# A change to a kernel

A Trainium2 kernel in raw Bass for eight cores. Each change is traced through the code before it is run; then its result is given, and at the end why.

## The inputs

From the reference program:

~~~python
kernel_name = 'mk_macaron_d2_jaxref_r8_d034b1'
~~~

The reference program's inputs, by name, type and shape, before any split over the cores:

~~~text
L0_attn_x: float32 [8, 256, 128]
L0_attn_Wqkv: float32 [384, 128]
L0_attn_Wproj: float32 [128, 128]
L0_attn_bproj: float32 [128]
L0_ffn_norm_g: float32 [128]
L0_ffn_norm_b: float32 [128]
L0_ffn_slot_g: float32 [128]
L0_ffn_slot_b: float32 [128]
L0_ffn_scale: float32 [1]
L0_ffn_slot_embeds: float32 [16, 64, 128]
L0_ffn_Wg: float32 [16, 128, 256]
L0_ffn_bg: float32 [16, 256]
L0_ffn_Wu: float32 [16, 128, 256]
L0_ffn_bu: float32 [16, 256]
L0_ffn_Wd: float32 [16, 256, 128]
L0_ffn_bd: float32 [16, 128]
L1_attn_Wq: float32 [128, 128]
L1_attn_Wk: float32 [128, 128]
L1_attn_Wv: float32 [128, 128]
L1_attn_Wo: float32 [128, 128]
L1_attn_bo: float32 [128]
L1_attn_proj: float32 [16, 32, 8]
L1_ffn_w1_w: float32 [512, 128]
L1_ffn_w1_s: float32 [512]
L1_ffn_w2_w: float32 [512, 128]
L1_ffn_w2_s: float32 [512]
L1_ffn_h1_w: float32 [512, 512]
L1_ffn_h1_s: float32 [512]
L1_ffn_h2_w: float32 [512, 512]
L1_ffn_h2_s: float32 [512]
L1_ffn_w3_w: float32 [128, 512]
L1_ffn_w3_s: float32 [128]
~~~

## The kernel

This version passes the check below. Parts that the changes do not touch are left out, as marked.

~~~python
from contextlib import ExitStack
import concourse.bass as bass
import concourse.mybir as mybir
import numpy as np
ALU = mybir.AluOpType
ACT = mybir.ActivationFunctionType
F32 = mybir.dt.float32
F32R = mybir.dt.float32r
BF16 = mybir.dt.bfloat16
I32 = mybir.dt.int32
U16 = mybir.dt.uint16
AX_X = mybir.AxisListType.X
AX_XY = mybir.AxisListType.XY
P = 128
CORES, SEQ, D = 8, 256, 128
PER = SEQ // P
EXPERTS, SLOTS, FE = 16, 64, 256
NSLOT = EXPERTS * SLOTS
ST = NSLOT // P
# ... lines 20 to 25 left out
HEADS, HD = 16, 8
FEAT = 32
HF = HEADS * FEAT
FG = HF // P
HG = HEADS // FG
QK_BANKS = (0, 1)
X_BANK = {"la": (6, 7), "f0": (0, 1), "fa": (4, 5)}
NORM_BANK = (3, 0)
KEY_ORDER = (1, 0)
PHI_BANK = ((0, 1), (4, 5))
VA = HG * HD + HG
HID = 512
HK = HID // P
# ... lines 39 to 43 left out
ATT_EPS = 1e-6
QK_SCALE = HD ** -0.5
MIXTURE_TILES = 14592
SLOT_BANK = ((2, 6), (3, 7))
DISP_BANK = (4, 5, 6, 4)
SUM_BANK = (7, 5, 7, 5)
ROWS_BY = ("PPAA", "VVAA")
# ... lines 51 to 57 stand in the diff
MOE_TOTALS = dict(
    LN_TOTALS, zt0=1, zt1=1, affine=1, z_full=1, logits=BANKS_L, max_s=BANKS_L, exp=ST, rz=1, disp_turned=BANKS_L,
    disp_a=BANKS_L // 2, disp_b=BANKS_L // 2, slots=BANKS_L, slots_t=BANKS_L, max_part=PER, max_turned=1, negmax_n=1, shifted=BANKS_L,
    comb=BANKS_L, gate_up=ST, biased=ST, gelu=ST // 2, hmid=ST // 2, hturned=ST, hmid_t=ST, down=ST // 2, eout=ST // 2, combined=PER, zcol=PER)
# ... lines 62 to 64 left out
TOTALS = {"m1": MOE_TOTALS, "f1": FFN_TOTALS}
# ... lines 66 to 78 left out
def build(nc, ins, out):
    with ExitStack() as ctx:
        def sb(name, shape, dtype=F32, scope=ctx):
            return scope.enter_context(nc.sbuf_tensor(name, shape, dtype))
        sems = {}
        def sem(name):
            stage, _, what = name.partition("_")
            if stage in ("m0", "m1", "f0", "f1") and what != "x":
                name = f"{stage[0]}_{what}"
            if name not in sems:
                sems[name] = ctx.enter_context(nc.semaphore(name))
            return sems[name]
# ... lines 91 to 93 left out
        def reached(name, value):
            return sem(name), value + earlier(name)
# ... lines 96 to 102 left out
        x = first[:, 0:TOKENS].rearrange("p (i d) -> p i d", i=PER)
        early = first[:, TOKENS:]
# ... lines 105 to 110 stand in the diff
        z = {st: sb(f"z_{st}", [P, PER, D]) for st in STAGES}
        bn = {st: sb(f"bn_{st}", [P, PER, 6]) for st in STAGES}
        mom = {st: sb(f"mom_{st}", [P, PER, 2]) for st in STAGES}
        var = {st: sb(f"var_{st}", [P, PER]) for st in STAGES}
        rstd = {st: sb(f"rstd_{st}", [P, PER]) for st in STAGES}
        x_bias = sb("x_bias", [P, 2, PER, D])
        w3_half = sb("w3_half", [P, D])
        den_rows = sb("den_rows", [1, P + D + HEADS])
        qk_feat = sb("qk_feat", [P, 2, HF])
# ... lines 120 to 134 left out
        disp_t = sb("disp_t", [P, ST, SEQ], F32, moe)
        disp = sb("disp", [P, BANKS_L, PER, 2 * P], F32, moe)
        comb = sb("comb", [P, ST, SEQ], F32, moe)
# ... lines 138 to 140 left out
        max_part = sb("max_part", [P, SEQ], F32, moe)
# ... lines 142 to 145 left out
        eout = sb("eout", [P, ST, D + 2], F32, moe)
        zcol = sb("zcol", [P, PER], F32, moe)
# ... lines 148 to 156 stand in the diff
        la_o = sb("la_o", [P, PER, D], F32, la)
# ... lines 158 to 164 stand in the diff
        fa_phi = sb("fa_phi", [P, 4, HF], F32, fav)
        fa_phit = sb("fa_phit", [P, PER, FG, P], F32, fav)
        fa_v = sb("fa_v", [P, PER, FG, VA], F32, fav)
        fa_eps = sb("fa_eps", [P, P], F32, fav)
        fa_kv = sb("fa_kv", [P, FG, VA], F32, fav)
        fa_den = sb("fa_den", [P, PER, HEADS], F32, fav)
        fa_o = sb("fa_o", [P, PER, D], F32, fav)
        fa_ot = sb("fa_ot", [P, SEQ], F32, fav)
        fav.close()
# ... lines 174 to 188 left out
        ps = ctx.enter_context(nc.psum_tensor("ps", [P, 8, 512], F32))
        block = ctx.enter_context(nc.Block())
        def half(i):
            return slice(i * P, i * P + P)
        def lt(name):
            return late[:, LATE[name]]
# ... lines 195 to 202 left out
        SH = ST // 2
# ... lines 204 to 206 left out
        def _(sp):
# ... lines 208 to 214 left out
            sp.dma_start(late[:], ins["late"]).then_inc(sem("ld_late"), 16)
# ... lines 216 to 221 left out
        def _(pool):
            def reciprocal_deviation(st):
                for i in range(PER):
                    pool.wait_ge(*reached(f"{st}_var", i + 1))
                    pool.tensor_tensor(rstd[st][:, i:i + 1], var[st][:, i:i + 1], half_power[:, 0:1], ALU.pow).then_inc(sem(f"{st}_rstd"), 1)
# ... lines 227 to 238 left out
                    pool.wait_ge(sem("ld_late"), 16)
# ... lines 240 to 257 left out
            pool.tensor_tensor(rstd["m0"][:], var["m0"][:], half_power[:, 0:PER], ALU.pow).then_inc(sem("m0_rstd"), PER)
# ... lines 259 to 261 left out
            pool.wait_ge(sem("ld_late"), 16)
# ... lines 263 to 273 left out
            rows = fa_phi[:, 0, :].rearrange("p (h m) -> p h m", m=FEAT)
# ... lines 275 to 277 left out
        def _(pe):
            def turn(dst, src):
                return pe.transpose(dst, src, ident)
# ... lines 281 to 289 left out
            def turn_tokens(st, banks):
                for i in range(PER):
                    pe.wait_ge(*reached(f"{st}_z", i + 1))
                    turn(ps[:, banks[i], 0:P], z[st][:, i, :])\
                        .then_inc(sem(f"{st}_zturned"), 1)
            def turn_slot_rows(h):
                for j in range(SH):
                    who = ROWS_BY[h][j]
                    pe.wait_ge(sem(f"slot_norm{who}{h}"), ROWS_BY[h][:j + 1].count(who))
                    mm = turn(ps[:, SLOT_BANK[h][j // 2], half(j % 2)], slot_rows[:, h * SH + j, :])
                    if j % 2:
                        mm.then_inc(sem("slot_turned"), 1)
            def moe_tensor(st):
# ... lines 303 to 317 left out
                for k in range(BANKS_L):
# ... lines 319 to 323 left out
                        pe.wait_ge(sem("qk_feat"), k + 1)
                    for h in range(2):
                        t = 2 * k + h
                        mm = pe.matmul(ps[:, k, h * SEQ:h * SEQ + SEQ], slot_t[:, half(t)], zt[:],
# ... lines 328 to 331 left out
                def turn_dispatch(k):
# ... lines 333 to 335 left out
                    for i in range(PER):
                        for h in range(2):
                            mm = turn(ps[:, DISP_BANK[k], i * SEQ + h * P:i * SEQ + h * P + P], disp_t[:, 2 * k + h, half(i)])
                    mm.then_inc(sem(f"{st}_disp_turned"), 1)
                def slots(k):
# ... lines 341 to 345 left out
                    for i in range(PER):
                        mm = pe.matmul(ps[:, SUM_BANK[k], 0:2 * P], z_full[:, i, :], disp[:, k, i, :], start=i == 0, stop=i == PER - 1)
# ... lines 348 to 356 left out
                for i in range(PER):
                    mm = turn(ps[:, 6, half(i)], max_part[:, half(i)])
                mm.then_inc(sem(f"{st}_max_turned"), 1)
                slots(3)
                def shift():
# ... lines 362 to 364 left out
                    for k in range(BANKS_L):
                        for i in range(PER):
                            mm = pe.matmul(ps[:, k, :].rearrange("p (h i n) -> p i h n", h=2, i=PER)[:, i],
# ... lines 368 to 370 left out
                        mm.then_inc(sem(f"{st}_shifted"), 1)
                def gate_and_up(t):
# ... lines 373 to 378 left out
                    for e in range(2):
                        mm = pe.matmul(ps[e * SLOTS:e * SLOTS + SLOTS, 4 + t % HALF_T, :], slots_t[:, t * P + e * SLOTS:t * P + e * SLOTS + SLOTS],
                                       w_up[:, t, e * 2 * FE:e * 2 * FE + 2 * FE], start=True, stop=True)
                    mm.then_inc(sem(f"{st}_gate_up"), 1)
                def turn_hidden(t):
# ... lines 384 to 388 left out
                    for f in range(2):
                        mm = turn(ps[:, t % HALF_T, half(f)], hmid[:, t, half(f)])
                    mm.then_inc(sem(f"{st}_hturned"), 1)
                def down(t):
# ... lines 393 to 402 left out
                    for f in range(2):
                        for e in range(2):
                            rows = slice(e * SLOTS, e * SLOTS + SLOTS)
                            at = e * 2 * D + f * D
                            mm = pe.matmul(ps[rows, bank, half(t % 2)], hmid_t[:, t, f * P + e * SLOTS:f * P + e * SLOTS + SLOTS],
                                           w_down[:, t, at:at + D], start=f == 0, stop=f == 1, skip_group_check=True)
                    if t % 2:
                        mm.then_inc(sem(f"{st}_down"), 1)
                def combine(t, i):
                    pe.wait_ge(*reached(f"{st}_eout", t // 2 + 1))
                    mm = pe.matmul(ps[:, 6 + i, 0:D + 1], comb[:, t, half(i)], eout[:, t, 0:D + 1], start=t == 0, stop=t == ST - 1)
                    if t == ST - 1:
                        mm.then_inc(sem(f"{st}_combined"), 1)
# ... lines 416 to 421 left out
                for t in range(HALF_T):
                    down(t)
# ... lines 424 to 430 stand in the diff
                for t in range(HALF_T, ST):
                    down(t)
                for pair in ((4, 5), (6, 7)):
                    for i in range(PER):
                        for t in pair:
                            combine(t, i)
# ... lines 437 to 462 stand in the diff
                features_of(0)
                pe.wait_ge(sem(f"{st}_qfeat"), 1)
                pe.wait_ge(sem(f"{st}_kv"), 2)
                for i in range(PER):
                    pe.matmul(ps[:, 4 + i, 0:D + HEADS], la_feat[:, 1, half(i)], la_kv[:], start=False, stop=True, skip_group_check=True)\
                        .then_inc(sem(f"{st}_sums"), 1)
                keep_clock(1, WARM["la_sums"])
# ... lines 470 to 472 left out
                for i in range(PER):
                    pe.wait_ge(sem(f"{st}_o"), i + 1)
                    turn(ps[:, 2 + i, 0:P], la_o[:, i, :]).then_inc(sem(f"{st}_oturned"), 1)
                for i in range(PER):
                    pe.wait_ge(sem(f"{st}_ot"), i + 1)
                    pe.matmul(ps[:, X_BANK[st][i], 0:D], la_ot[:, half(i)], lt("wproj"), start=False, stop=True, skip_group_check=True)\
                        .then_inc(sem(f"{st}_projected"), 1)
                features_of(1)
                keep_clock(2, WARM[st])
            def ffn_tensor(st):
                def network(exact):
# ... lines 484 to 494 left out
                    for layer in range(2):
# ... lines 496 to 500 left out
                        for k, name in first + ((1, "lo"), (2, "hi"), (2, "lo")):
# ... lines 502 to 506 left out
                            if st == "f0" and layer == 1 and name == "hi" and k in (1, 2):
                                pe.wait_ge(*reached(f"{st}_whole1", k))
                                residual(st, k - 1, x[:, k - 1, :])
                        pe.wait_ge(*reached(f"{st}_hi{layer}", HK))
                        pe.wait_ge(*reached(f"{st}_lo{layer}", HK))
                        for o in range(HK):
# ... lines 513 to 518 stand in the diff
                with pe.If(any_low != 0):
                    network(False)
# ... lines 521 to 527 stand in the diff
                        mm = pe.matmul(ps[:, i, 0:D], act_whole[:, 2, k, half(i)], ffw[:, H2 + k * D:H2 + k * D + D],
                                       start=k == 0 and st == "f1", stop=k == HK - 1, skip_group_check=True)
                        if k == HK - 1:
                            mm.then_inc(sem(f"{st}_last"), 1)
                if st != "f1":
                    keep_clock(2, WARM[st])
# ... lines 534 to 542 stand in the diff
                        for r in range(2):
                            at = i * P + r * 64
# ... lines 545 to 565 stand in the diff
                    pe.matmul(ps[:, 2, 0:FG * VA], fa_eps[:], va[:, i, :], start=i == 0, stop=False, skip_group_check=True)
                for n, i in enumerate(KEY_ORDER):
                    pe.wait_ge(sem(f"{st}_exp"), n + 1)
                    for g in range(FG):
                        for r in range(2):
                            at = g * P + r * 64
                            mm = pe.matmul(ps[r * 64:r * 64 + 64, 2, g * VA:g * VA + VA], fa_phi[:, i, at:at + 64],
                                           fa_v[:, i, g, :], start=False, stop=n == PER - 1, skip_group_check=True)
                mm.then_inc(sem(f"{st}_kv_sums"), 1)
                for i in range(PER):
                    pe.wait_ge(sem(f"{st}_exp"), PER + i + 1)
                    for g in range(FG):
                        mm = turn(ps[:, PHI_BANK[i][g // 2], half(g % 2)], fa_phi[:, PER + i, half(g)])
                        if g % 2:
                            mm.then_inc(sem(f"{st}_phi_turned"), 1)
                pe.wait_ge(sem(f"{st}_kv"), 1)
                for i in range(PER):
                    for side in range(2):
                        pe.wait_ge(sem(f"{st}_phit{side}"), i + 1)
                    for g in range(FG):
                        for r in range(2):
                            mm = pe.matmul(ps[r * 64:r * 64 + 64, 6 + i, g * VA:g * VA + VA], fa_phit[:, i, g, r * 64:r * 64 + 64], fa_kv[:, g, :],
                                           start=True, stop=True)
                    mm.then_inc(sem(f"{st}_sums"), 1)
# ... lines 590 to 593 left out
                for i in range(PER):
                    pe.wait_ge(sem(f"{st}_o"), i + 1)
                    turn(ps[:, i, 0:P], fa_o[:, i, :]).then_inc(sem(f"{st}_oturned"), 1)
                for i in range(PER):
                    pe.wait_ge(sem(f"{st}_ot"), i + 1)
                    pe.matmul(ps[:, X_BANK[st][i], 0:D], fa_ot[:, half(i)], fw[:, 3 * D:4 * D], start=False, stop=True, skip_group_check=True)\
                        .then_inc(sem(f"{st}_projected"), 1)
# ... lines 601 to 604 left out
        def _(act):
# ... lines 606 to 611 left out
            def keep_rows(st, i):
                before = BEFORE[st]
                act.wait_ge(*reached(f"{st}_z", i + 1))
                act.copy(x[:, i, :], ps[:, X_BANK[before][i], 0:D]).then_inc(sem(f"{before}_x"), 1)
            def moe_scalar(st):
# ... lines 617 to 622 left out
                def dispatch(k):
                    act.wait_ge(*reached(f"{st}_disp_turned", k + 1))
                    act.copy(disp[:, k].rearrange("p i n -> p (i n)"), ps[:, DISP_BANK[k], :]).then_inc(sem(f"{st}_disp_a"), 1)
# ... lines 626 to 641 left out
                def slots_turned_out(h):
                    act.wait_ge(sem("slot_turned"), 2 * h + 1)
                    act.activation(slot_t[:, h * 512:h * 512 + 2 * P], ps[:, SLOT_BANK[h][0], 0:2 * P], ACT.Identity,
                                   bias=slot_col[:, 1:2], scale=slot_col[:, 0:1]).then_inc(sem("slot_tA"), 1)
                def tokens_out(i):
                    act.wait_ge(*reached(f"{st}_zturned", i + 1))
                    act.activation(zt[:, half(i)], ps[:, 4 + i, 0:P], ACT.Identity, bias=early_col("norm_b"), scale=early_col("norm_g"))\
                        .then_inc(sem(f"{st}_zt{i}"), 1)
# ... lines 650 to 677 left out
                def hidden_out(t):
                    act.wait_ge(*reached(f"{st}_hturned", t + 1))
                    act.copy(hmid_t[:, t, :], ps[:, t % HALF_T, 0:FE]).then_inc(sem(f"{st}_hmid_t"), 1)
# ... lines 681 to 689 left out
                if st == "m1":
# ... lines 691 to 693 left out
                if st == "m1":
                    for u in range(2, CHECKS):
                        low_halves(u)
                if st == "m1":
                    act.preload_act_table(ACT.Silu)
# ... lines 699 to 714 stand in the diff
                features_of(0)
                for i in range(PER):
                    act.wait_ge(sem(f"{st}_oturned"), i + 1)
# ... lines 718 to 723 stand in the diff
                    act.wait_ge(*reached(f"{st}_zturned", i + 1))
                    act.copy(fz_hi[:, half(i)], ps[:, 6 + i, 0:P]).then_inc(sem(f"{st}_zhi"), 1)
                scales = lt("ffn_s")
                def silu(o):
                    act.wait_ge(*reached(f"{st}_gate", o + 1))
                    act.activation(silu_out[:, o, :], ps[:, o, 0:SEQ], ACT.Silu, scale=scales[:, o:o + 1]).then_inc(sem(f"{st}_silu"), 1)
                def rounded(o):
                    act.wait_ge(*reached(f"{st}_mixed", o + 1))
                    act.copy(act_hi[:, 0, o, :], act_whole[:, 0, o, :]).then_inc(sem(f"{st}_hi0"), 1)
# ... lines 733 to 738 left out
                act.preload_act_table(ACT.Gelu)
                for layer in range(2):
                    for o in range(HK):
                        act.wait_ge(*reached(f"{st}_hidden{layer}", o + 1))
                        scale = scales[:, (2 + layer) * HK + o:(2 + layer) * HK + o + 1]
                        if layer == 0:
# ... lines 745 to 763 stand in the diff
                        act.wait_ge(*((sem(f"{st}_subP"), 1) if a == 0 else (sem(f"{st}_sub"), a)))
                        act.activation(fa_phi[:, a, :], fa_phi[:, a, :], ACT.Exp, scale=rstd[st][:, a % PER:a % PER + 1]).then_inc(sem(f"{st}_exp"), 1)
                for i in range(PER):
                    act.wait_ge(sem(f"{st}_rstd"), i + 1)
                act.wait_ge(sem(f"{st}_vrows"), 1)
                for i in range(PER):
                    act.mul(fa_v[:, i, :, 0:HG * HD], ps[:, 1, half(i)].rearrange("p (g d) -> p g d", g=FG), rstd[st][:, i:i + 1])\
                        .then_inc(sem(f"{st}_v"), 1)
                exponentials(KEY_ORDER)
                exponentials(range(PER, 2 * PER))
                for i in range(PER):
                    act.wait_ge(sem(f"{st}_phi_turned"), 2 * i + 1)
                    act.activation(fa_phit[:, i, 0:FG // 2].rearrange("p g n -> p (g n)"), ps[:, PHI_BANK[i][0], 0:2 * P], ACT.Identity, bias=fa_eps[:, 0:1])\
                        .then_inc(sem(f"{st}_phit0"), 1)
                act.preload_act_table(ACT.Silu)
                for i in range(PER):
                    act.wait_ge(sem(f"{st}_oturned"), i + 1)
                    act.copy(fa_ot[:, half(i)], ps[:, i, 0:P]).then_inc(sem(f"{st}_ot"), 1)
            for st in STAGES:
                {"m": moe_scalar, "l": linear_attention_scalar, "f": ffn_scalar}[st[0]](st) if st != "fa" else favor_scalar(st)
            act.wait_ge(sem("f1_x"), PER)
# ... lines 785 to 798 stand in the diff
                for i in range(PER):
                    dve.wait_ge(*(rows_ready(st, i)))
                    dve.bn_stats(bn[st][:, i, :], rows_of_x(st, i)).then_inc(*go.step())
# ... lines 802 to 812 stand in the diff
            def first_moments():
                go = Steps("m0_moments")
                dve.wait_ge(sem("ld_first"), 16)
                for i in range(PER):
                    dve.bn_stats(bn["m0"][:, i, :], x[:, i, :]).then_inc(*go.step())
                for i in range(PER):
                    dve.wait_ge(go.sem, i + 1)
                    dve.bn_aggr(mom["m0"][:, i, :], bn["m0"][:, i, :]).then_inc(*go.step())
                dve.wait_ge(go.sem, go.n)
                dve.tensor_scalar(var["m0"][:], mom["m0"][:, :, 1], 1.0 + LN_EPS, LN_EPS * LN_EPS, ALU.mult, ALU.add).then_inc(sem("m0_var"), PER)
# ... lines 823 to 826 left out
            def slot_moments(h):
# ... lines 828 to 832 left out
                dve.tensor_scalar(slot_r[:, 0, cut], slot_stat[:, cut, 1], LN_EPS, None, ALU.add).then_inc(sem("slot_var"), 1)
            def slots_turned_out(h):
                dve.wait_ge(sem("slot_turned"), 2 * h + 2)
                dve.wait_ge(sem("slot_col"), 2)
                dve.tensor_scalar(slot_t[:, h * 512 + 2 * P:h * 512 + 512], ps[:, SLOT_BANK[h][1], 0:2 * P], slot_col[:, 0:1], slot_col[:, 1:2],
                                  ALU.mult, ALU.add).then_inc(sem("slot_tV"), 1)
            def token_out(st, i):
                dve.wait_ge(*reached(f"{st}_zturned", i + 1))
                dve.tensor_scalar(zt[:, half(i)], ps[:, 4 + i, 0:P], early_col("norm_g"), early_col("norm_b"), ALU.mult, ALU.add)\
                    .then_inc(sem(f"{st}_zt{i}"), 1)
# ... lines 843 to 856 left out
            def slot_columns():
                dve.wait_ge(sem("ld_first"), 16)
                for k, name in enumerate(("slot_g", "slot_b")):
                    dve.tensor_tensor(slot_col[:, k:k + 1], early_col(name), early_col("scale"), ALU.mult).then_inc(sem("slot_col"), 1)
            def moe_vector(st):
                if st == "m0":
# ... lines 863 to 869 left out
                    scaled(st)
# ... lines 871 to 874 left out
                    slot_norms(1)
                    logit_maximum(st, 0)
# ... lines 877 to 883 stand in the diff
                    token_out(st, 1)
                    for k in range(BANKS_L):
# ... lines 886 to 890 left out
                for i in range(PER):
                    dve.tensor_reduce(max_part[:, half(i)], ps[:, 0:BANKS_L, :].rearrange("p k (h i n) -> p i n k h", h=2, i=PER)[:, i],
# ... lines 893 to 895 left out
                dve.tensor_reduce(negmax_n[:], ps[:, 6, 0:SEQ].rearrange("p (i s) -> p i s", i=PER), AX_X, ALU.max, negate=True)\
# ... lines 897 to 903 left out
                def mix(t):
                    dve.wait_ge(*reached(f"{st}_gelu", t // 2 + 1))
                    at = t % HALF_T
                    dve.tensor_tensor(hmid[:, t:t + 2, :], gate_up_of(t, 2, slice(FE, 2 * FE)), gate[:, at:at + 2, :], ALU.mult).then_inc(sem(f"{st}_hmid"), 1)
                def experts_out(t):
                    dve.wait_ge(*reached(f"{st}_down", t // 2 + 1))
                    dve.tensor_tensor(eout[:, t:t + 2, 0:D], ps[:, 4 + t // 2 % 2, 0:2 * D].rearrange("p (t d) -> p t d", t=2),
                                      w_down[:, t:t + 2, DOWN_BIAS:], ALU.add).then_inc(sem(f"{st}_eout"), 1)
# ... lines 912 to 926 left out
                if st == "m1":
# ... lines 928 to 931 left out
                if st == "m1":
                    dve.wait_ge(sem("la_x"), PER)
                for i in range(PER):
                    dve.wait_ge(*reached(f"{st}_combined", i + 1))
                    dve.reciprocal(zcol[:, i:i + 1], ps[:, 6 + i, D:D + 1]).then_inc(sem(f"{st}_zcol"), 1)
# ... lines 937 to 961 stand in the diff
                for i in range(PER):
                    dve.wait_ge(sem(f"{st}_divide"), i + 1)
                    dve.tensor_tensor(la_o[:, i, :].rearrange("p (h d) -> p h d", d=HD), ps[:, 4 + i, 0:D].rearrange("p (h d) -> p h d", d=HD),
                                      la_den[:, i, :].unsqueeze(2).broadcast_to([P, HEADS, HD]), ALU.mult).then_inc(sem(f"{st}_o"), 1)
            def ffn_vector(st):
                def low(layer, o, ready):
                    dve.wait_ge(*reached(f"{st}_hi{layer}", o + 1))
                    dve.wait_ge(*reached(f"{st}_{ready}", o + 1))
                    dve.tensor_tensor(act_lo[:, layer, o, :], act_whole[:, layer, o, :], as32(act_hi[:, layer, o, :]), ALU.subtract)\
                        .then_inc(sem(f"{st}_lo{layer}"), 1)
                normalise(st)
                scaled(st)
                for i in range(PER):
                    dve.wait_ge(*reached(f"{st}_zhi", i + 1))
                    dve.tensor_tensor(fz_lo[:, half(i)], ps[:, 6 + i, 0:P], as32(fz_hi[:, half(i)]), ALU.subtract).then_inc(sem(f"{st}_zlo"), 1)
                scales = lt("ffn_s")
                for o in range(HK):
                    dve.wait_ge(*reached(f"{st}_up", o + 1))
                    dve.wait_ge(*reached(f"{st}_silu", o + 1))
                    dve.scalar_tensor_tensor(act_whole[:, 0, o, :], ps[:, 4 + o, 0:SEQ], scales[:, HK + o:HK + o + 1], silu_out[:, o, :],
                                             ALU.mult, ALU.mult).then_inc(sem(f"{st}_mixed"), 1)
                    if o >= 1:
                        low(0, o - 1, "mixed")
# ... lines 985 to 992 stand in the diff
                    low(1, o, "whole1")
                if st == "f1":
                    dve.wait_ge(sem("fa_x"), PER)
                for i in range(PER if st == "f1" else 0):
                    dve.wait_ge(*reached(f"{st}_last", i + 1))
                    dve.tensor_tensor(x[:, i, :], ps[:, i, 0:D], x[:, i, :], ALU.add).then_inc(sem(f"{st}_x"), 1)
            def favor_vector(st):
                def by_head(ap):
                    return ap.rearrange("p (h m) -> p h m", m=FEAT)
                def maximum(a):
                    dve.wait_ge(sem(f"{st}_xw"), a + 1)
                    dve.tensor_reduce(fa_max[:, a, :], by_head(ps[:, 4 + a, :]), AX_X, ALU.max).then_inc(sem(f"{st}_max"), 1)
                def shift(a):
# ... lines 1006 to 1008 left out
                    dve.wait_ge(sem(f"{st}_rstd"), i + 1)
                    dve.scalar_tensor_tensor(fa_shift[:, a, :], ps[:, NORM_BANK[a // PER], i * HEADS:i * HEADS + HEADS], rstd[st][:, i:i + 1],
                                             fa_max[:, a, :], ALU.mult, ALU.add).then_inc(sem(f"{st}_shift"), 1)
                def subtract(a):
                    dve.wait_ge(sem(f"{st}_shift"), a + 1)
# ... lines 1014 to 1021 stand in the diff
                shift(1)
                subtract(1)
                for step in (maximum, shift, subtract):
# ... lines 1025 to 1027 left out
                dve.tensor_tensor(fa_kv[:], ps[:, 2, 0:FG * VA].rearrange("p (g v) -> p g v", g=FG), lt("featmask").unsqueeze(1).broadcast_to([P, FG, VA]),
                                  ALU.mult).then_inc(sem(f"{st}_kv"), 1)
# ... lines 1030 to 1032 left out
                for i in range(PER):
                    dve.wait_ge(sem(f"{st}_phi_turned"), 2 * i + 2)
                    dve.tensor_scalar(fa_phit[:, i, FG // 2:].rearrange("p g n -> p (g n)"), ps[:, PHI_BANK[i][1], 0:2 * P], ATT_EPS, None, ALU.add)\
                        .then_inc(sem(f"{st}_phit1"), 1)
                for i in range(PER):
                    dve.wait_ge(sem(f"{st}_sums"), i + 1)
                    dve.tensor_scalar(den[i], sums[i][:, :, HG * HD:], ATT_EPS * FEAT, None, ALU.add).then_inc(*go.step())
# ... lines 1040 to 1042 left out
                    dve.tensor_tensor(fa_o[:, i, :].rearrange("p (g h d) -> p g h d", g=FG, h=HG),
                                      sums[i][:, :, 0:HG * HD].rearrange("p g (h d) -> p g h d", h=HG),
                                      den[i].unsqueeze(3).broadcast_to([P, FG, HG, HD]), ALU.mult).then_inc(sem(f"{st}_o"), 1)
            for st in STAGES:
                {"m": moe_vector, "l": linear_attention_vector, "f": ffn_vector}[st[0]](st) if st != "fa" else favor_vector(st)
def arrange(a):
# ... lines 1049 to 1052 left out
    rows = lambda m, k: np.ascontiguousarray(m.reshape(k, P, -1).transpose(1, 0, 2).reshape(P, -1))
# ... lines 1054 to 1084 left out
def kernel(**inputs):
# ... lines 1086 to 1091 left out
    tokens = a["L0_attn_x"].reshape(CORES, PER, P, D).transpose(0, 2, 1, 3).reshape(CORES, P, TOKENS)
# ... lines 1093 to 1098 left out
~~~

## The check

Each version is built for the chip and then run in the instruction-level simulator with its race detector on. The run must end, and the outputs must be finite and agree with the reference within bounds. A version can fail by a data race, a semaphore race, a deadlock, NaN or inf, wrong values, a read of memory that it has not written, or a refusal by the build. The simulator fills memory that was never written with NaN and refuses most reads of bytes that still belong to an earlier tile.

## Change 1, to the kernel above

~~~diff
--- before.py
+++ after.py
@@ -51,7 +51,7 @@
 TOKENS = PER * D
 CHECKS = 4
 HALF_T = ST // 2
-WARM = {"start": 4, "tokens": 4, "rows": 2, "slots": 2, "m0": 3, "la_sums": 2, "la": 4, "m1": 3, "f0": 4, "fa_sums": 2, "fa": 9}
+WARM = {"start": 4, "tokens": 4, "rows": 2, "slots": 2, "m0": 0, "la_sums": 2, "la": 4, "m1": 2, "f0": 1, "fa_sums": 2, "fa": 9}
 STAGES = ("m0", "la", "m1", "f0", "fa", "f1")
 BEFORE = dict(zip(STAGES, ("ld",) + STAGES[:-1]))
 LN_TOTALS = dict(moments=2 * PER, var=PER, rstd=PER, z=PER, zturned=PER)
@@ -105,6 +105,7 @@
         late = sb("late", [P, N_LATE])
         ident = early[:, EARLY["ident"]]
         ident_r = sb("ident_r", [P, P], F32R)
+        centre = sb("centre", [P, P])
         norm_rows = sb("norm_rows", [P, 2 * D])
         half_power = sb("half_power", [P, ST // 2])
         zeros = sb("zeros", [P, 512])
@@ -148,9 +149,10 @@
         moe.close()
         la = ExitStack()
         la_zt = sb("la_zt", [P, SEQ], F32, la)
+        la_xt = sb("la_xt", [P, SEQ], F32, la)
         la_v = sb("la_v", [P, PER, D + 2], F32, la)
         la_exp = sb("la_exp", [P, 2, SEQ], F32, la)
-        la_min = sb("la_min", [P, 2, SEQ], F32, la)
+        la_relu = sb("la_relu", [P, 2, SEQ], F32, la)
         la_feat = sb("la_feat", [P, 2, SEQ], F32, la)
         la_kv = sb("la_kv", [P, D + HEADS], F32, la)
         la_den = sb("la_den", [P, PER, HEADS], F32, la)
@@ -158,7 +160,7 @@
         la_ot = sb("la_ot", [P, SEQ], F32, la)
         la.close()
         fav = ExitStack()
-        fa_zt = sb("fa_zt", [P, SEQ], F32, fav)
+        fa_xt = sb("fa_xt", [P, SEQ], F32, fav)
         fa_sq = sb("fa_sq", [P, 2, SEQ], F32, fav)
         fa_max = sb("fa_max", [P, 4, HEADS], F32, fav)
         fa_shift = sb("fa_shift", [P, 4, HEADS], F32, fav)
@@ -424,7 +426,7 @@
                 for t in range(HALF_T, ST):
                     turn_hidden(t)
                 if st == "m0":
-                    pe.wait_ge(sem("twos"), 1)
+                    pe.wait_ge(sem("filled"), 1)
                 for t in range(HALF_T):
                     for i in range(PER):
                         combine(t, i)
@@ -437,26 +439,39 @@
                     if st == "m1" and pair[0] == 4:
                         pe.wait_ge(sem("inexact_max"), 1)
                         turn(ps[0:1, 4, 0:P], inexact_max[:, 0:1]).then_inc(sem("inexact_turned"), 1)
+                if st == "m0":
+                    pe.wait_ge(sem("ld_late"), 16)
+                    pe.wait_ge(sem("filled"), 2)
+                    pe.matmul(ps[:, 1, 0:2 * D], centre[:], lt("wqkv")[:, D:3 * D], start=True, stop=True).then_inc(sem("centred"), 1)
+                else:
+                    pe.matmul(ps[:, 3, 0:3 * D], centre[:], lt("fw")[:, 0:3 * D], start=True, stop=True).then_inc(sem("centred"), 1)
                 keep_clock_long(2, WARM[st])
             def linear_attention_tensor(st):
                 def features_of(k):
                     pe.matmul(ps[:, QK_BANKS[k], :], lt("wqk_rows")[:, k * D:k * D + D], lt("proj_bd"), start=True, stop=True).then_inc(sem("qk_feat_ps"), 1)
-                turn_tokens(st, (0, 7))
-                pe.wait_ge(sem("ld_late"), 16)
-                wqkv = lt("wqkv")
-                for i in range(PER):
-                    pe.wait_ge(sem(f"{st}_zt"), i + 1)
-                    pe.matmul(ps[:, 2 + i, 0:D], la_zt[:, half(i)], wqkv[:, D:2 * D], start=True, stop=True).then_inc(sem(f"{st}_keys"), 1)
-                pe.matmul(ps[:, 1, 0:SEQ], wqkv[:, 0:D], la_zt[:], start=True, stop=True).then_inc(sem(f"{st}_queries"), 1)
-                for i in range(PER):
-                    mm = pe.matmul(ps[:, 7, half(i)], la_zt[:, half(i)], wqkv[:, 2 * D:3 * D], start=True, stop=True)
+                wqkv, fw = lt("wqkv"), lt("fw")
+                for i in range(PER):
+                    pe.wait_ge(sem("m0_x"), i + 1)
+                    turn(ps[:, 4 + i, 0:P], x[:, i, :]).then_inc(sem(f"{st}_xturned"), 1)
+                for k in range(2):
+                    mm = pe.matmul(ps[:, 6, half(k)], fw[:, k * D:k * D + D], centre[:], start=True, stop=True)
+                mm.then_inc(sem("centred"), 1)
+                for i in range(PER):
+                    pe.wait_ge(sem(f"{st}_xt"), i + 1)
+                    pe.matmul(ps[:, 2 + i, 0:D], la_xt[:, half(i)], wqkv[:, D:2 * D], start=True, stop=True).then_inc(sem(f"{st}_keys"), 1)
+                pe.wait_ge(sem("weights"), 2)
+                for i in range(PER):
+                    mm = pe.matmul(ps[:, 6, half(i)], la_xt[:, half(i)], wqkv[:, 2 * D:3 * D], start=True, stop=True)
                 mm.then_inc(sem(f"{st}_values"), 1)
                 pe.wait_ge(sem("den_rows"), 3)
                 for i in range(PER):
                     pe.matmul(ps[:, 4 + i, 0:D + HEADS], den_rows[:, 0:P], den_rows[:, P:], start=True, stop=False, skip_group_check=True)
-                pe.wait_ge(sem(f"{st}_v"), 1)
-                pe.wait_ge(sem("la_ones"), 1)
-                for i in range(PER):
+                turn_tokens(st, (0, 7))
+                pe.wait_ge(sem(f"{st}_zt"), PER)
+                pe.matmul(ps[:, 1, 0:SEQ], wqkv[:, 0:D], la_zt[:], start=True, stop=True).then_inc(sem(f"{st}_queries"), 1)
+                pe.wait_ge(sem("filled"), 3)
+                for i in range(PER):
+                    pe.wait_ge(sem(f"{st}_v"), i + 1)
                     pe.wait_ge(sem(f"{st}_kfeat"), i + 1)
                     mm = pe.matmul(ps[:, 6, 0:D + 1], la_feat[:, 0, half(i)], la_v[:, i, 0:D + 1], start=i == 0, stop=i == PER - 1)
                 mm.then_inc(sem(f"{st}_kv_sums"), 1)
@@ -513,6 +528,7 @@
                             product(HK - 1, act_hi, o)
                             product(HK - 1, act_lo, o).then_inc(sem(f"{st}_hidden{layer}"), 1)
                 if st == "f0":
+                    pe.wait_ge(sem("weights"), 3)
                     pe.wait_ge(sem("inexact"), 1)
                     pe.wait_ge(sem("ffw_hi"), 16)
                 any_low = pe.value_load(inexact[:], min_val=0, max_val=1)
@@ -521,7 +537,7 @@
                 with pe.If(any_low == 0):
                     network(True)
                 if st == "f0":
-                    pe.wait_ge(sem("w3_scaled"), 1)
+                    pe.wait_ge(sem("w3_scaled"), 2)
                 for k in range(HK):
                     pe.wait_ge(*reached(f"{st}_whole2", k + 1))
                     for i in range(PER):
@@ -534,9 +550,9 @@
             def favor_tensor(st):
                 fw = lt("fw")
                 def transposed(k):
-                    pe.matmul(ps[:, 0, 0:SEQ], fw[:, k * D:k * D + D], fa_zt[:], start=True, stop=True).then_inc(sem(f"{st}_qk"), 1)
+                    pe.matmul(ps[:, 0, 0:SEQ], fw[:, k * D:k * D + D], fa_xt[:], start=True, stop=True).then_inc(sem(f"{st}_qk"), 1)
                 def features(a):
-                    pe.matmul(ps[:, 4 + a, :], fa_zt[:, half(a % 2)], qk_feat[:, a // 2, :], start=True, stop=True).then_inc(sem(f"{st}_xw"), 1)
+                    pe.matmul(ps[:, 4 + a, :], fa_xt[:, half(a % 2)], qk_feat[:, a // 2, :], start=True, stop=True).then_inc(sem(f"{st}_xw"), 1)
                 def norms(k):
                     pe.wait_ge(sem(f"{st}_sq"), k + 1)
                     for i in range(PER):
@@ -545,21 +561,23 @@
                             mm = pe.matmul(ps[r * 64:r * 64 + 64, NORM_BANK[k], i * HEADS:i * HEADS + HEADS], fa_sq[:, k, at:at + 64],
                                            lt("headcols"), start=True, stop=True)
                     mm.then_inc(sem(f"{st}_norms"), 1)
-                turn_tokens(st, (6, 7))
-                pe.wait_ge(sem(f"{st}_zt"), 1)
+                for i in range(PER):
+                    pe.wait_ge(sem("f0_x"), i + 1)
+                    turn(ps[:, 6 + i, 0:P], x[:, i, :]).then_inc(sem(f"{st}_xturned"), 1)
+                pe.wait_ge(sem(f"{st}_xt"), 1)
                 features(0)
-                pe.wait_ge(sem(f"{st}_zt"), PER)
+                pe.wait_ge(sem(f"{st}_xt"), PER)
                 transposed(0)
                 features(1)
                 norms(0)
                 features(2)
                 transposed(1)
                 for i in range(PER):
-                    mm = pe.matmul(ps[:, 1, half(i)], fa_zt[:, half(i)], fw[:, 2 * D:3 * D], start=True, stop=True)
+                    mm = pe.matmul(ps[:, 1, half(i)], fa_xt[:, half(i)], fw[:, 2 * D:3 * D], start=True, stop=True)
                 mm.then_inc(sem(f"{st}_vrows"), 1)
                 features(3)
                 norms(1)
-                pe.wait_ge(sem("fa_const"), 2)
+                pe.wait_ge(sem("filled"), 5)
                 pe.wait_ge(sem(f"{st}_v"), PER)
                 va = fa_v[:].rearrange("p i g v -> p i (g v)")
                 for i in range(PER):
@@ -699,16 +717,32 @@
                 else:
                     act.preload_act_table(ACT.Exp)
             def linear_attention_scalar(st):
-                for i in range(PER):
+                def key_exponentials(i):
+                    act.wait_ge(sem(f"{st}_keys"), i + 1)
+                    act.wait_ge(sem(f"{st}_rstd"), i + 1)
+                    act.activation(la_exp[:, 0, half(i)], ps[:, 2 + i, 0:D], ACT.Exp, scale=rstd[st][:, i:i + 1]).then_inc(sem(f"{st}_kexp"), 1)
+                def values(i):
+                    act.wait_ge(sem(f"{st}_values"), 1)
+                    act.mul(la_v[:, i, 0:D], ps[:, 6, half(i)], rstd[st][:, i:i + 1]).then_inc(sem(f"{st}_v"), 1)
+                def turned_out(i):
                     act.wait_ge(sem(f"{st}_zturned"), i + 1)
                     act.copy(la_zt[:, half(i)], ps[:, 7 * i, 0:P]).then_inc(sem(f"{st}_zt"), 1)
-                for i in range(PER):
-                    act.wait_ge(sem(f"{st}_keys"), i + 1)
-                    act.activation(la_exp[:, 0, half(i)], ps[:, 2 + i, 0:D], ACT.Exp).then_inc(sem(f"{st}_kexp"), 1)
+                act.wait_ge(sem("centred"), 1)
+                act.copy(lt("wqkv")[:, D:3 * D], ps[:, 1, 0:2 * D]).then_inc(sem("weights"), 1)
+                for i in range(PER):
+                    act.wait_ge(sem(f"{st}_xturned"), i + 1)
+                    act.copy(la_xt[:, half(i)], ps[:, 4 + i, 0:P]).then_inc(sem(f"{st}_xt"), 1)
+                act.wait_ge(sem("centred"), 2)
+                act.copy(lt("wqk_rows"), ps[:, 6, 0:2 * D]).then_inc(sem("weights"), 1)
+                key_exponentials(0)
+                values(0)
+                turned_out(0)
+                key_exponentials(1)
+                turned_out(1)
+                values(1)
                 act.wait_ge(sem(f"{st}_queries"), 1)
                 act.activation(la_exp[:, 1, :], ps[:, 1, 0:SEQ], ACT.Exp).then_inc(sem(f"{st}_qexp"), 1)
-                act.wait_ge(sem(f"{st}_values"), 1)
-                act.copy(la_v[:, :, 0:D], ps[:, 7, 0:SEQ].rearrange("p (i c) -> p i c", i=PER)).then_inc(sem(f"{st}_v"), 1)
+                act.activation(la_relu[:, 1, :], ps[:, 1, 0:SEQ], ACT.Relu).then_inc(sem(f"{st}_qrelu"), 1)
                 def features_of(k):
                     act.wait_ge(sem("qk_feat_ps"), k + 1)
                     act.mul(qk_feat[:, k, :], ps[:, QK_BANKS[k], :], QK_SCALE).then_inc(sem("qk_feat"), 1)
@@ -718,6 +752,9 @@
                     act.copy(la_ot[:, half(i)], ps[:, 2 + i, 0:P]).then_inc(sem(f"{st}_ot"), 1)
                 features_of(1)
             def ffn_scalar(st):
+                if st == "f0":
+                    act.wait_ge(sem("centred"), 3)
+                    act.copy(lt("fw")[:, 0:3 * D], ps[:, 3, 0:3 * D]).then_inc(sem("weights"), 1)
                 for i in range(PER):
                     if st == "f1":
                         keep_rows(st, i)
@@ -745,19 +782,20 @@
                             act.activation(act_hi[:, 1, o, :], ps[:, o, 0:SEQ], ACT.Gelu, scale=scale).then_inc(sem(f"{st}_hi1"), 1)
                         act.activation(act_whole[:, layer + 1, o, :], ps[:, 4 * layer + o, 0:SEQ], ACT.Gelu, scale=scale)\
                             .then_inc(sem(f"{st}_whole{layer + 1}"), 1)
-                if st == "f0":
-                    act.preload_act_table(ACT.Exp)
             def favor_scalar(st):
                 for i in range(PER):
-                    keep_rows(st, i)
-                    act.wait_ge(sem(f"{st}_zturned"), i + 1)
-                    act.copy(fa_zt[:, half(i)], ps[:, 6 + i, 0:P]).then_inc(sem(f"{st}_zt"), 1)
+                    act.wait_ge(*reached("f0_last", i + 1))
+                    act.copy(x[:, i, :], ps[:, X_BANK["f0"][i], 0:D]).then_inc(sem("f0_x"), 1)
+                for i in range(PER):
+                    act.wait_ge(sem(f"{st}_xturned"), i + 1)
+                    act.copy(fa_xt[:, half(i)], ps[:, 6 + i, 0:P]).then_inc(sem(f"{st}_xt"), 1)
                 def squares(k):
                     act.wait_ge(sem(f"{st}_qk"), k + 1)
                     act.activation(fa_sq[:, k, :], ps[:, 0, 0:SEQ], ACT.Square, scale=QK_SCALE * 0.5 ** 0.5).then_inc(sem(f"{st}_sq"), 1)
                 squares(0)
                 act.wait_ge(sem(f"{st}_max"), 1)
                 act.copy(fa_phi[:, 0, :], ps[:, 4, :]).then_inc(sem(f"{st}_copied"), 1)
+                act.preload_act_table(ACT.Exp)
                 squares(1)
                 def exponentials(tiles):
                     for a in tiles:
@@ -785,14 +823,14 @@
             act.dma_start(out.rearrange("(t p) d -> p t d", p=P)[:, 1, :], x[:, 1, :]).then_inc(sem("stored"), 16)
         @block.vector
         def _(dve):
+            def in_psum(before):
+                return before in ("la", "fa")
             def rows_ready(st, i):
                 before = BEFORE[st]
-                if before not in X_BANK:
-                    return sem(f"{before}_x"), i + 1
-                return reached(f"{before}_last", i + 1) if before == "f0" else (sem(f"{before}_projected"), i + 1)
+                return sem(f"{before}_projected" if in_psum(before) else f"{before}_x"), i + 1
             def rows_of_x(st, i):
                 before = BEFORE[st]
-                return ps[:, X_BANK[before][i], 0:D] if before in X_BANK else x[:, i, :]
+                return ps[:, X_BANK[before][i], 0:D] if in_psum(before) else x[:, i, :]
             def normalise(st):
                 go = Steps(f"{st}_moments")
                 a, b = (1.0 + LN_EPS, LN_EPS * LN_EPS) if st[0] == "m" else (1.0, LN_EPS)
@@ -802,11 +840,9 @@
                     dve.wait_ge(go.sem, go.n)
                     dve.bn_aggr(mom[st][:, i, :], bn[st][:, i, :]).then_inc(*go.step())
                     dve.wait_ge(go.sem, go.n)
-                    if st == "fa":
-                        dve.tensor_scalar(z[st][:, i, :], rows_of_x(st, i), mom[st][:, i, 0:1], None, ALU.subtract).then_inc(sem(f"{st}_z"), 1)
                     dve.tensor_scalar(var[st][:, i:i + 1], mom[st][:, i, 1:2], a, b, ALU.mult, ALU.add).then_inc(sem(f"{st}_var"), 1)
-            def scaled(st):
-                for i in range(PER):
+            def scaled(st, *tiles):
+                for i in tiles or range(PER):
                     dve.wait_ge(*reached(f"{st}_rstd", i + 1))
                     dve.tensor_scalar(z[st][:, i, :], rows_of_x(st, i), mom[st][:, i, 0:1], rstd[st][:, i:i + 1], ALU.subtract, ALU.mult)\
                         .then_inc(sem(f"{st}_z"), 1)
@@ -877,7 +913,8 @@
                     slots_turned_out(1)
                     for k in range(1, BANKS_L):
                         logit_maximum(st, k)
-                    dve.memset(eout[:, :, D:D + 2], 2.0).then_inc(sem("twos"), 1)
+                    dve.memset(eout[:, :, D:D + 2], 2.0).then_inc(sem("filled"), 1)
+                    dve.tensor_scalar(centre[:], ident, 1.0 / D, None, ALU.subtract).then_inc(sem("filled"), 1)
                 else:
                     normalise(st)
                     scaled(st)
@@ -937,25 +974,29 @@
                     dve.wait_ge(*reached(f"{st}_zcol", i + 1))
                     dve.scalar_tensor_tensor(x[:, i, :], ps[:, 6 + i, 0:D], zcol[:, i:i + 1], x[:, i, :], ALU.mult, ALU.add).then_inc(sem(f"{st}_x"), 1)
             def linear_attention_vector(st):
+                def positive_keys(i):
+                    dve.wait_ge(sem(f"{st}_kexp"), i + 1)
+                    dve.tensor_scalar(la_relu[:, 0, half(i)], ps[:, 2 + i, 0:D], rstd[st][:, i:i + 1], 0.0, ALU.mult, ALU.max)\
+                        .then_inc(sem(f"{st}_krelu"), 1)
                 def key_features(i):
-                    dve.wait_ge(sem(f"{st}_kexp"), i + 1)
-                    dve.tensor_scalar(la_min[:, 0, half(i)], la_exp[:, 0, half(i)], 1.0, None, ALU.min).then_inc(sem(f"{st}_kmin"), 1)
-                    dve.wait_ge(sem(f"{st}_kmin"), i + 1)
-                    dve.scalar_tensor_tensor(la_feat[:, 0, half(i)], ps[:, 2 + i, 0:D], 0.0, la_min[:, 0, half(i)], ALU.max, ALU.add)\
+                    dve.wait_ge(sem(f"{st}_krelu"), i + 1)
+                    dve.scalar_tensor_tensor(la_feat[:, 0, half(i)], la_exp[:, 0, half(i)], 1.0, la_relu[:, 0, half(i)], ALU.min, ALU.add)\
                         .then_inc(sem(f"{st}_kfeat"), 1)
                 normalise(st)
-                scaled(st)
-                dve.memset(la_v[:, :, D:D + 2], 1.0).then_inc(sem("la_ones"), 1)
-                for i in range(PER):
-                    key_features(i)
-                dve.wait_ge(sem(f"{st}_qexp"), 1)
-                dve.tensor_scalar(la_min[:, 1, :], la_exp[:, 1, :], 1.0, None, ALU.min).then_inc(sem(f"{st}_qmin"), 1)
-                dve.wait_ge(sem(f"{st}_qmin"), 1)
-                dve.scalar_tensor_tensor(la_feat[:, 1, :], ps[:, 1, 0:SEQ], 0.0, la_min[:, 1, :], ALU.max, ALU.add).then_inc(sem(f"{st}_qfeat"), 1)
+                scaled(st, 0)
+                positive_keys(0)
+                scaled(st, 1)
+                dve.memset(la_v[:, :, D:D + 2], 1.0).then_inc(sem("filled"), 1)
+                key_features(0)
+                positive_keys(1)
+                key_features(1)
                 dve.wait_ge(sem("ld_late"), 16)
                 dve.wait_ge(sem(f"{st}_kv_sums"), 1)
                 dve.tensor_scalar(la_kv[:, D:D + HEADS], lt("headcols"), ps[:, 6, D:D + 1], None, ALU.mult).then_inc(sem(f"{st}_kv"), 1)
                 dve.tensor_tensor(la_kv[:, 0:D], ps[:, 6, 0:D], lt("headmask"), ALU.mult).then_inc(sem(f"{st}_kv"), 1)
+                dve.wait_ge(sem(f"{st}_qexp"), 1)
+                dve.wait_ge(sem(f"{st}_qrelu"), 1)
+                dve.scalar_tensor_tensor(la_feat[:, 1, :], la_exp[:, 1, :], 1.0, la_relu[:, 1, :], ALU.min, ALU.add).then_inc(sem(f"{st}_qfeat"), 1)
                 for i in range(PER):
                     dve.wait_ge(sem(f"{st}_sums"), i + 1)
                     dve.reciprocal(la_den[:, i, :], ps[:, 4 + i, D:D + HEADS]).then_inc(sem(f"{st}_divide"), 1)
@@ -985,8 +1026,8 @@
                 low(0, HK - 1, "mixed")
                 if st == "f0":
                     w3 = ffw[:, H2:].rearrange("p (k d) -> p k d", k=HK)
-                    dve.tensor_scalar(w3_half[:], lt("w3_s"), 0.5, None, ALU.mult).then_inc(sem("w3_half"), 1)
-                    dve.wait_ge(sem("w3_half"), 1)
+                    dve.tensor_scalar(w3_half[:], lt("w3_s"), 0.5, None, ALU.mult).then_inc(sem("w3_scaled"), 1)
+                    dve.wait_ge(sem("w3_scaled"), 1)
                     dve.wait_ge(sem("ld_ffw"), 16)
                     dve.tensor_tensor(w3, w3, w3_half[:].unsqueeze(1).broadcast_to([P, HK, D]), ALU.mult).then_inc(sem("w3_scaled"), 1)
                 for o in range(HK):
@@ -1014,8 +1055,8 @@
                     dve.tensor_tensor(by_head(fa_phi[:, a, :]), by_head(ps[:, 4 + a, :]),
                                       fa_shift[:, a, :].unsqueeze(2).broadcast_to([P, HEADS, FEAT]), ALU.subtract).then_inc(sem(f"{st}_sub"), 1)
                 normalise(st)
-                dve.memset(fa_v[:, :, :, HG * HD:], 1.0).then_inc(sem("fa_const"), 1)
-                dve.memset(fa_eps[:], ATT_EPS).then_inc(sem("fa_const"), 1)
+                dve.memset(fa_v[:, :, :, HG * HD:], 1.0).then_inc(sem("filled"), 1)
+                dve.memset(fa_eps[:], ATT_EPS).then_inc(sem("filled"), 1)
                 maximum(0)
                 maximum(1)
                 shift(0)
~~~

### Trace

1. Hunks in order.
 - WARM: m0 3→0, m1 3→2, f0 4→1.
 - New buffer `centre` [P,P].
 - la scope: adds `la_xt`, renames `la_min` to `la_relu`. fav scope: `fa_zt` becomes `fa_xt`.
 - PE in m0/m1: `twos` becomes `filled`; a centring matmul goes into bank 1 (m0) or bank 3 (m1), incrementing `centred`.
 - PE in la: x is turned in banks 4 and 5, wqk rows are centred in bank 6, keys go to banks 2 and 3, values move from bank 7 to bank 6, z is turned later, and `la_v` is waited per tile.
 - PE in f0: `weights` 3 and `w3_scaled` 2. PE in fa: x is turned in banks 6 and 7, and `filled` 5 is waited.
 - ACT in la: reordered, with weight copies, per-tile values and Relu. ACT in f0: copies fw. ACT in fa: copies x first, and the Exp table preload moves.
 - DVE: `in_psum`, `scaled(st, *tiles)`, `centre`, `positive_keys`, query features after kv, and merged semaphores.

2. `filled`. DVE increments it for eout's twos (1), `centre` (2), la_v's ones (3), fa_v's ones (4) and fa_eps (5). The waits are 1, 2, 3 and 5. All increments come from one in-order queue, so each value names one prefix of writes. `w3_scaled` is 1 after w3_half and 2 after the product; DVE waits 1 and PE waits 2. Both close.

3. `centred` and `weights`. PE raises `centred` to 1 at the end of m0, 2 in la and 3 at the end of m1. ACT answers each in order with `weights` 1, 2, 3. PE waits 2 before the values and 3 before f0's network. Is wqkv centred before the keys read it? The keys wait `la_xt` ≥ i+1, and ACT issues its wqkv copy before the la_xt copies. Starts are ordered on ACT; whether the wqkv copy's completion is covered by a later ACT increment rests on its strict FIFO queue ("ACT/DVE are strict FIFO" in the Trainium skill's TensorE page). No contradiction is visible.

4. Arithmetic. `dve.tensor_scalar(centre[:], ident, 1.0 / D, None, ALU.subtract)` gives I − 1/128, which is symmetric. `matmul(centre, W)` is C·W. `matmul(fw_k, centre)` is fw_kᵀ·C, the rows form of C·W provided `wqk_rows` holds the transposes of fw's q and k blocks; `arrange` is left out. Keys become rstd·(x·C·Wk); queries keep the uncentred block `wqkv[:, 0:D]` with the scaled z. min(exp,1) + max(k,0) is the earlier feature. In fa, centred fw with raw x equals the earlier (x − mean) with plain fw. The algebra holds.

5. Bank 1 at the end of m0. Its last earlier use is turned hidden tile 5, read by ACT into hmid_t. The combines wait for every eout, which depends on the downs and hence on hmid_t; the exact wait in `down` is left out. The next writer of bank 1 is the queries matmul, after `weights` 2, so ACT's copy is over. Bank 3 at the end of m1: ACT's f0 copy precedes `weights` 3, and the gate products in bank 3 come after that wait. It closes.

6. la, banks 4 and 5. The turn of x waits `m0_x` i+1. ACT reads 4+i into la_xt. The den_rows matmul writes 4+i only after PE has waited `la_xt` 1 and 2 in the keys loop. This closes.

7. la, bank 6, trip by trip.
 - The wqk rows: PE writes columns 0–255 after `m0_x` 2, when DVE has finished with banks 6 and 7. ACT copies them and raises `weights` to 2.
 - The values: PE waits `weights` 2, then writes `ps[:, 6, half(i)]`, that is columns 0–127 and 128–255, and raises `la_values` to 1.
 - ACT reads in `values(i)`: `act.mul(la_v[:, i, 0:D], ps[:, 6, half(i)], ...)`, raising `la_v` to 1 and then 2.
 - The sums: `pe.matmul(ps[:, 6, 0:D + 1], la_feat[:, 0, half(i)], la_v[:, i, 0:D + 1], start=i == 0, ...)` writes columns 0–128.
 Does the i=0 sum wait until ACT has read tile 1's columns 128–255?

8. The last waits ahead of that i=0 matmul are `la_zt` ≥ 2, `filled` ≥ 3, `la_v` ≥ 1 and `la_kfeat` ≥ 1. ACT's order is `key_exponentials(0)`, `values(0)`, `turned_out(0)`, `key_exponentials(1)`, `turned_out(1)`, `values(1)`. So `la_zt` = 2 is reached before `values(1)` is even issued, and `la_v` ≥ 1 is met by `values(0)`.

9. Can `la_kfeat` 1 or `filled` 3 imply `values(1)`? DVE's path is `scaled(st, 0)`, `positive_keys(0)` (needs `la_kexp` 1), `scaled(st, 1)`, the memset, then `key_features(0)`. None of these needs `la_v` 2. The queries matmul between the `la_zt` wait and the sum writes bank 1 and waits for nothing more from ACT. No path orders `values(1)` before the i=0 sum.

10. Overlap. Tile 1's read covers columns 128–255 of bank 6 on all partitions. The i=0 sum covers 0–128. Column 128, the key-feature sum from the ones column, is shared: tile 1's value for channel 0 can be overwritten while unread. Even without the common column, it is ACT reading and PE writing one bank in the same quadrants; the Trainium skill's PSUM page makes that a collision that software must exclude by semaphore. The only wait with `la_v` 2 is at trip i=1, after the i=0 write. In the version before, values sat in bank 7 and one `la_v` increment covered both tiles, so the sums in bank 6 met no such reader.

11. Timing. When `la_zt` reaches 2, ACT proceeds straight to `values(1)` while PE runs the queries and then the sum. The two are close together, and nothing orders them on any schedule.

12. Remaining places. Deadlock in la: ACT's `values(0)` needs PE's values matmul, which needs `weights` 2; PE's turn of z needs la_z 2, from DVE's `scaled(st, 1)`, which follows `positive_keys(0)` and so needs `la_kexp` 1 from ACT; no cycle appears. `scaled(st, 0)` gives the tuple (0,), which is truthy, so tile 0 is done rather than all tiles.

13. fa: ACT copies x from banks 0 and 1 after `f0_last`; PE waits `f0_x` 1 and 2 before writing bank 0 or 1. DVE now reads x under `f0_x`. z["fa"] is no longer written, and none of the printed lines reads it. New operands are fp32 on ACT, DVE and PE with legal memories; no Pool access to PSUM is added. Space: `centre` adds 512 bytes per partition and `la_xt` 1 KiB to the la scope, both small.

14. Weighing. The centring algebra, the shared semaphores and the banks outside la close as far as the printed lines show. One fault stands: the first kv sum may overwrite bank 6, column 128 included, while ACT's `values(1)` is still to read it. No wait orders the pair, so the race detector should report it in the la stage, before any value comparison. The forecast is a data race on PSUM bank 6.

Verdict before the run: it fails with a data race (chance of passing: 4 in 100).

### Result

The version failed with a data race.

~~~text
PsumBankConflict: PSUM bank conflict (core 0): PE WRITE(ps) and the earlier Activation READ(ps) both use PSUM bank 6, partitions 0-31, and nothing orders them: the earlier instruction is Activation instruction #49 and engine PE is only synchronized with Activation instructions through #48.
Prior Instruction I-1347 : ACT Activation wait:S[la_values]>=1 out=[dt.float32@la_v_set+130:[[260, 128], [1, 128]]] in=[dt.float32@ps_set+3200:[[4096, 128], [1, 128]], 0, dt.float32@rstd_la_set+1:[[2, 128], [1, 1]], 0] func=ActivationFunctionType.Identity  update:S[la_v]++1
Current Instruction I-393 :  PE Matmult wait:S[la_kfeat]>=1 out=[dt.float32@ps_set+3072:[[4096, 128], [1, 129]]] in=[dt.float32@la_v_set:[[260, 128], [1, 129]], dt.float32@la_feat_set:[[512, 128], [1, 128]]] start_tensor_calc=True stop_tensor_calc=False tile_size=(128, 128) tile_position=(0, 0) 
~~~

## Trying a fix

Steps 8 to 10 found this. Activation #49, I-1347, is `values(1)`: its `ps_set+3200` is bank 6, column 128. PE's I-393 is the i=0 sum, 129 columns from 3072. PE knows Activation only through #48, so that sum must wait for `la_v` 2.

~~~diff
--- before.py
+++ after.py
@@ -472,5 +472,5 @@
                 pe.wait_ge(sem("filled"), 3)
                 for i in range(PER):
-                    pe.wait_ge(sem(f"{st}_v"), i + 1)
+                    pe.wait_ge(sem(f"{st}_v"), PER)
                     pe.wait_ge(sem(f"{st}_kfeat"), i + 1)
                     mm = pe.matmul(ps[:, 6, 0:D + 1], la_feat[:, 0, half(i)], la_v[:, i, 0:D + 1], start=i == 0, stop=i == PER - 1)
~~~

With `la_v` at 2 before the first sum, both ACT reads of bank 6 are over. No cycle appears: `values(1)` needs `la_values` 1, `la_zturned` 2 and the earlier key steps, all issued by PE before the new wait. No space or count changes. The risk that remains is a second fault hidden behind this one, in the left-out scope reuse, the f0 and fa stages, or the numerical bounds; success is more likely than not. Chance of passing: 77 in 100.

The patched version passed the check.

The run confirms that the wait for `la_v` 2 removes the report and that no second fault fails the check; the patched version was not run on a chip. It cures the fault and gives up only the overlap of `values(1)` with the first sum. The forecast's "all issued by PE" is too wide: ACT's key steps also wait for `la_rstd`, which Pool raises.

## Why change 1 failed

By the message and the Trainium skill's PSUM page, two engines in one bank and quadrant must be ordered. Before the change the values were in bank 7 and one copy covered both tiles, so the sums in bank 6 met no such reader. By that page a collision in time raises an error and mostly spoils the read, and an early sum would replace column 128, so the result on a chip can be wrong (not run).

The trace in hindsight. The first forecast was right, with the pair and bank named. Steps 8 to 10 decided it.

Step 8 says more than the code shows in "before `values(1)` is even issued": `la_zt` 2 marks the end of `turned_out(1)`, the instruction ahead of `values(1)`, so it does not imply that `values(1)` is done, but whether `values(1)` has been issued by then is not shown. The argument needs only the former.

Step 13's order holds: PE's two `f0_x` waits, ahead of the turns into banks 6 and 7, come before `transposed(0)`, its first write of bank 0 in fa.

Step 4 rested on `arrange`, step 5 on the left-out wait in `down`. The patched version shows that the centring and the merged semaphores meet the check.

To carry over. When a change moves an operand into a PSUM bank that a later matmul group reuses, and splits its evacuation into per-tile steps, check that the group's first write is ordered, by a wait or through other waits, after every tile's read of that bank in the quadrants it writes, not just after its own tile's.
